# A change to a kernel

A Trainium2 kernel in raw Bass. Each change is traced through the code before it is run; then its result is given, and at the end why.

## The inputs

The reference program's inputs, by name, type and shape:

~~~text
x: float32 [2, 512, 128]
ctx_1024: float32 [2, 154, 128]
fside_Bx16xSxS2_0: float32 [2, 16, 512, 154]
fside_BxSxS2_0: float32 [2, 512, 154]
mask_BxS2_bk0: bool [2, 154]
mask_BxS2_ik0: int32 [2, 154]
g_xattn: float32 [4]
g_ffn: float32 [4]
L0_xattn_Wq: float32 [128, 1024]
L0_xattn_Wk: float32 [128, 1024]
L0_xattn_Wv: float32 [128, 1024]
L0_xattn_Wo: float32 [1024, 128]
L0_xattn_bo: float32 [128]
L0_ffn_router_w: float32 [32, 128]
L0_ffn_expert_weights: float32 [32, 128, 128]
L1_xattn_Wq: float32 [128, 128]
L1_xattn_bq: float32 [128]
L1_xattn_Wk: float32 [128, 128]
L1_xattn_bk: float32 [128]
L1_xattn_Wv: float32 [128, 128]
L1_xattn_bv: float32 [128]
L1_xattn_Wo: float32 [128, 128]
L1_xattn_bo: float32 [128]
L1_ffn_U1: float32 [128, 32]
L1_ffn_V1: float32 [32, 512]
L1_ffn_b1: float32 [512]
L1_ffn_U2: float32 [512, 32]
L1_ffn_V2: float32 [32, 128]
L1_ffn_b2: float32 [128]
L2_xattn_Wq: float32 [128, 128]
L2_xattn_bq: float32 [128]
L2_xattn_Wk: float32 [128, 128]
L2_xattn_bk: float32 [128]
L2_xattn_Wv: float32 [128, 128]
L2_xattn_bv: float32 [128]
L2_xattn_beta_risk: float32 []
L2_xattn_beta_prio: float32 []
L2_xattn_beta_impl: float32 []
L2_ffn_weight: float32 [128, 128]
L2_ffn_bias: float32 [128]
L3_xattn_q_w: float32 [128, 128]
L3_xattn_q_b: float32 [128]
L3_xattn_k_w: float32 [128, 128]
L3_xattn_k_b: float32 [128]
L3_xattn_v_w: float32 [128, 128]
L3_xattn_v_b: float32 [128]
L3_ffn_gate_w: float32 [16, 128]
L3_ffn_expert_bias: float32 [16]
L3_ffn_w1: float32 [16, 64, 128]
L3_ffn_b1: float32 [16, 64]
L3_ffn_w2: float32 [16, 128, 64]
L3_ffn_b2: float32 [16, 128]
L3_ffn_w3: float32 [16, 64, 128]
L3_ffn_b3: float32 [16, 64]
L3_ffn_sw1: float32 [128, 128]
L3_ffn_sb1: float32 [128]
L3_ffn_sw2: float32 [128, 128]
L3_ffn_sb2: float32 [128]
L3_ffn_sw3: float32 [128, 128]
L3_ffn_sb3: float32 [128]
~~~

## The kernel

This version passes the check below. Parts that the changes do not touch are left out, as marked.

~~~python
from contextlib import ExitStack
import concourse.bass as bass
from concourse import mybir
F32 = mybir.dt.float32
BF16 = mybir.dt.bfloat16
I32 = mybir.dt.int32
U32 = mybir.dt.uint32
U16 = mybir.dt.uint16
U8 = mybir.dt.uint8
ALU = mybir.AluOpType
ACT = mybir.ActivationFunctionType
AX = mybir.AxisListType
B, S, D, SK = 2, 512, 128, 154
KM, KR = 128, SK - 128
RR = 4 * KR
KP = 160
TILES = S // 128
HALVES = 16
HT = S
BR = 3
NP = 5
E0, E3 = 32, 16
F3N = 1 + E3 // 2
NB = 3
NEG = -1.0e30
KINDS = ["attn", "moe0", "attn", "lowrank", "attn2", "fp8", "attn", "moe3"]
UNITS = {0: 8, 2: 16, 6: 16}
LAGS = {0: (3, 5, 6, 8), 2: (3, 5, 8, 10), 6: (3, 5, 8, 10)}
PARTS = [(0, 0), (0, 1), (1, 0), (1, 1), (0, 2), (2, 0), (1, 2)]
CR = 16 * len(PARTS) + 1
def kind(q):
    return KINDS[q // 2]
def layer(q):
    return q // 4
def steps(s, first, last):
    n, (lag, v_first, v_last, end) = UNITS[s], LAGS[s]
    for k in range(first, last):
        if lag < k <= 2 * n + lag and k > first:
            yield "collect", *unit(s, k - lag - 1)
        ahead = s == 2
        if k == 0 and ahead:
            yield "feed", *unit(s, 0)
        if k + ahead < 2 * n:
            yield "feed", *unit(s, k + ahead)
        if k < 2 * n:
            yield "scores", *unit(s, k)
        if s == 0 and 2 <= k < 2 * n + 2:
            yield "normalise", *unit(s, k - 2)
        if lag <= k < 2 * n + lag:
            yield "transpose", *unit(s, k - lag)
        for pair in range(4):
            since = k - ((pair + 1) * n // 2 - 1)
            q, p = 2 * s + pair // 2, pair % 2
            if s > 0 and since == 2:
                yield "sums", q, p
            if s > 0 and since == 4:
                yield "turn sums", q, p
            if s > 0 and since == 6:
                yield "expand", q, p
            if v_first <= since <= v_last:
                yield "values", q, (p, since - v_first)
            if since == v_last:
                yield "evacuate", q, p
            if since == end:
                yield "finish", q, p
    if last > first and lag < last <= 2 * n + lag:
        yield "collect", *unit(s, last - lag - 1)
def unit(s, k):
    return 2 * s + k // UNITS[s], k % UNITS[s]
def tail_end(s):
    return UNITS[s] + LAGS[s][3]
def second_tail(s):
    return 21 if s == 0 else 2 * UNITS[s] + 2
def head_steps(q):
    k0 = q % 2 * UNITS[q // 2]
    return steps(q // 2, k0, k0 + 2)
def rest_steps(q, part):
    s, n = q // 2, UNITS[q // 2]
    if q % 2 == 0:
        cuts = (2, 4, 6, n) if s == 0 else (2, 5, 8, n)
    else:
        first = tail_end(s)
        cuts = (first, first + 2, first + 4, second_tail(s))
    return steps(s, cuts[part], cuts[part + 1])
def tail_steps(q):
    s, n = q // 2, UNITS[q // 2]
    return steps(s, n + 2, tail_end(s)) if q % 2 == 0 else steps(s, second_tail(s), n + tail_end(s))
def rest_units(part):
    return (range(2, 5), range(5, 8), range(8, 16))[part]
def walk(head, tail, stats, turn, project, rest):
    for part in (stats, turn, project):
        part(0)
    for q in range(HALVES):
        head(q)
        if q > 0:
            tail(q - 1)
        for i, part in enumerate((stats, turn, project)):
            if q + 1 < HALVES:
                part(q + 1)
            rest(q, i)
    tail(HALVES - 1)
PREP = [("k", 1), ("v", 1, 0), ("v", 1, 1), ("k", 3), ("v", 3, 0), ("v", 3, 1), ("k", 2), ("v", 2, 0), ("v", 2, 1)]
def moe3_units(part):
    return (range(1, 3), range(3, 5), range(5, F3N - 1))[part]
def t_uses():
    keys = []
    for h in range(8):
        keys += [("k0", h), ("v0", h)]
    keys += [("a0", h) for h in range(8)]
    keys += [("vo", b, i) for b in range(B) for i in range(2)] + [("vr", b) for b in range(B)]
    def of_steps(events):
        for what, q, n in events:
            if what == "transpose":
                keys.append(("t", q, n))
            if what == "turn sums":
                keys.append(("rt", q, n))
            if what == "expand":
                keys.append(("rx", q, n))
            if what == "finish":
                keys.append(("fin", q, n))
    def head(q):
        if kind(q) == "attn":
            of_steps(head_steps(q))
    def tail(q):
        if kind(q) == "attn":
            of_steps(tail_steps(q))
        elif kind(q) != "moe0":
            keys.append(("fin", q))
    def turn(q):
        keys.append(("ln", q))
    def project(q):
        if kind(q) in ("attn", "attn2") and q >= 2:
            keys.append(("q", q))
        elif kind(q) in ("moe0", "moe3"):
            keys.append(("logits", q))
        elif kind(q) == "lowrank":
            keys.append(("p1", q))
    def rest(q, part):
        if kind(q) == "attn":
            of_steps(rest_steps(q, part))
        elif q == 2:
            keys.extend(PREP[3 * part:3 * part + 3])
        elif kind(q) == "lowrank" and part == 0:
            keys.append(("q1", q))
        elif kind(q) == "attn2" and part == 0:
            keys.extend([("main", q), ("rem", q)])
        elif q == 10 and part == 2:
            keys.extend([("amax_t", q), ("amax_b", q)])
        elif kind(q) == "moe3":
            if part == 0:
                keys.extend([("gates", q), ("gb", q, 1)])
            keys.extend([("gb", q, n + 1) for n in moe3_units(part)])
    walk(head, tail, lambda q: None, turn, project, rest)
    return keys
def s_uses():
    keys = []
    for q in range(HALVES):
        n = {"attn": UNITS.get(q // 2), "moe0": 16, "lowrank": 2, "attn2": 1, "fp8": 0, "moe3": F3N}[kind(q)]
        keys += [(q, i) for i in range(n)]
    return keys
def build(nc, t, out):
    T_USE = {key: (i % 2, i // 2) for i, key in enumerate(t_uses())}
    S_USE = {key: (i % 2, i // 2) for i, key in enumerate(s_uses())}
    P_KEYS = [(q, n) for q in range(HALVES) for n in range(UNITS[q // 2] if kind(q) == "attn" else
                                                           1 if kind(q) == "attn2" else 0)]
    P_USE = {key: i for i, key in enumerate(P_KEYS)}
    M_USE = {key: i for i, key in enumerate((q, tt) for q in range(HALVES) if kind(q) == "attn" for tt in range(TILES))}
    O_KEYS = [(q, p) for q in range(HALVES) if kind(q) == "attn" for p in range(2)] + [(q, 0) for q in (14, 15)]
    O_USE = {key: i for i, key in enumerate(O_KEYS)}
    PAIR_USE = {key: i for i, key in enumerate((q, p) for q in (4, 5, 12, 13) for p in range(2))}
    P_READY = {8: 17, 9: 18}
    BIAS_USE = {key: i for i, key in enumerate((q, n) for q in (4, 5) for n in range(16))}
    with ExitStack() as ctx:
        def sb(name, shape, dt=F32):
            return ctx.enter_context(nc.sbuf_tensor(name, shape, dt))
        def ps(name, cols):
            return ctx.enter_context(nc.psum_tensor(name, [128, cols], F32))
        def sem(name):
            return ctx.enter_context(nc.semaphore(name))
# ... lines 180 to 237 left out
        all_masked = sb("all_masked", [128, 2])
        expo = sb("expo", [128, 4])
        xnT = [sb(f"xnT{b}", [128, HT]) for b in range(B)]
        qT = sb("qT", [128, HT])
        parts = sb("parts", [128, 3, HT], BF16)
        left = sb("left", [128, HT])
        xn = sb("xn", [128, TILES, D])
        stats = sb("stats", [128, TILES, 6])
        meanvar = sb("meanvar", [128, TILES, 2])
        vareps = sb("vareps", [128, TILES])
        rstd = sb("rstd", [128, TILES])
        probs = sb("probs", [128, NP, SK, 4])
        negmax = sb("negmax", [128, NP, 4])
        sums = sb("sums", [128, NP, 4])
        pair_sums = sb("pair_sums", [128, 2, 2, 16])
        pair_rsums = sb("pair_rsums", [128, 2, 2, 16])
        rT = sb("rT", [16, 256])
        rexp = sb("rexp", [128, 2, 256])
        rsums = sb("rsums", [128, NP, 4])
        pT = sb("pT", [128, 2, 20, 256])
        oT = sb("oT", [128, 2, 256])
        spare = sb("spare", [128, 4])
        kT0 = pT[:, 0, 0:10, :].rearrange("p a c -> p (a c)").rearrange("p (h k) -> p h k", h=8)
        vT0 = pT[:, 0, 10:20, :].rearrange("p a c -> p (a c)").rearrange("p (h b k) -> p h b k", h=8, b=B)
        vT0_rem = pT[:, 1, 0:8, 0:B * RR].rearrange("p h (b c) -> p h b c", b=B)
        qs = [early[:, 2 * i:2 * i + 2].rearrange("p i h c -> p (i h c)").bitcast(BF16).rearrange(
            "p (a c) -> p a c", a=8) for i in range(2)]
        mult0, acc0 = (pT[:, i, 10:18, :].rearrange("p a c -> p (a c)").rearrange("p (i c) -> p i c", i=2)
                       for i in range(2))
        red0 = sb("red0", [128, D])
        lg = sb("lg", [128, TILES, 32])
        lsel = sb("lsel", [128, TILES, 32])
        ex = sb("ex", [128, TILES, 32])
        hit = sb("hit", [128, 2, TILES, 32])
        gate = sb("gate", [128, 2, TILES, 32])
        gate_parts = sb("gate_parts", [128, 2, TILES, 3 * E3])
        part_b = sb("part_b", [128, TILES, E3], BF16)
        top8 = sb("top8", [128, TILES, 8])
        idx8 = sb("idx8", [128, TILES, 8], U32)
        idxf = sb("idxf", [128, TILES, 2])
        gsum = sb("gsum", [128, 2, TILES])
        work = bias1[:, :, :, :].rearrange("p i h k -> p (i h k)")
        hidden = work[:, 0:2048].rearrange("p (n c) -> p n c", n=4)
        fq = work[:, 5120:6144].rearrange("p (n c) -> p n c", n=2)
        p1 = fq[0:32, 0, :]
        q1 = fq[0:33, 1, :]
        a1, h3, hg = (work[:, c:c + 1024].rearrange("p (n c) -> p n c", n=2) for c in (3072, 4096, 5120))
        oT3 = work[:, 6144:6656]
        x8 = work[:, 2048:2560].bitcast(BF16).rearrange("p (b c) -> p b c", b=B)
        am = sb("am", [128, 2])
        am2 = sb("am2", [2, 4])
        fsc = sb("fsc", [128, 8])
        w8 = sb("w8", [128, 128], BF16)
        psS = ps("psS", 2048)
        slot_view = psS[:, :].rearrange("p (s g c) -> p s g c", s=2, g=4)
        psT = [ps("psT0", 512), ps("psT1", 512)]
        psO = ps("psO", 512)
        psM = ps("psM", 512)
        LOADS = ["const", "ctxT", "x", "wk0_0", "wv0_0", "wk0_4", "wv0_4", "wq0T", "wo0", "cols", "wide", "rows", "routerT", "w_exp0",
                 "masks1", "masks3", "sq", "phi", "u1", "v1", "u2", "v2b", "pair_sel", "gate3T", "w1T", "w3T",
                 "w2T", "b2_exp"]
        loaded = {n: sem(f"loaded_{n}") for n in LOADS}
        bias_loaded = [sem(f"bias_loaded{i}") for i in range(8)]
        t_full, t_free = ([sem(f"t_{w}{i}") for i in range(2)] for w in ("full", "free"))
        s_full, s_free = ([sem(f"s_{w}{i}") for i in range(2)] for w in ("full", "free"))
        m_full, m_free, o_full, o_free = (sem(n) for n in ("m_full", "m_free", "o_full", "o_free"))
        dve_done = sem("dve_done")
        pool_done = sem("pool_done")
        zeroed = sem("zeroed")
        consts_ready = sem("consts_ready")
        tanh_ready = sem("tanh_ready")
        eps_added = sem("eps_added")
        rstd_ready = sem("rstd_ready")
        xn_ready = sem("xn_ready")
        xnT_ready = sem("xnT_ready")
        max_ready = sem("max_ready")
        bias_exp_done = sem("bias_exp_done")
        rsum_ready = sem("rsum_ready")
        probs_ready = sem("probs_ready")
        split = sem("split")
        q_stacked = [sem(f"q_stacked{i}") for i in range(4)]
        k_stacked = {i: sem(f"k_stacked{i}") for i in (1, 3)}
        ones_set = sem("ones_set")
        parts_saved = [sem(f"parts_saved{i}") for i in range(3)]
        sums_ready = sem("sums_ready")
        rexp_ready = sem("rexp_ready")
        exp_in = sem("exp_in")
        exp_out = sem("exp_out")
        gate_ready = sem("gate_ready")
        acc_first = sem("acc_first")
        mult_ready = sem("mult_ready")
        acc_added = sem("acc_added")
        acc_read = sem("acc_read")
        hidden_ready = sem("hidden_ready")
        q1_ready = sem("q1_ready")
        silu_ready = sem("silu_ready")
        y_done = sem("y_done")
        am_ready = sem("am_ready")
        quant_ready = sem("quant_ready")
        x_final = sem("x_final")
        stored = sem("stored")
        def t_bank(key):
            return psT[T_USE[key][0]]
        def wait_t_free(eng, key):
            i, n = T_USE[key]
            if n > 0:
                eng.wait_ge(t_free[i], n)
        def wait_t_full(eng, key):
            i, n = T_USE[key]
            eng.wait_ge(t_full[i], n + 1)
        def wait_t_read(eng, key):
            i, n = T_USE[key]
            eng.wait_ge(t_free[i], n + 1)
        def slot(q, n):
            return slot_view[:, S_USE[q, n][0]]
        def wait_s_free(eng, q, n):
            i, k = S_USE[q, n]
            if k > 0:
                eng.wait_ge(s_free[i], k)
        def wait_s_full(eng, q, n):
            i, k = S_USE[q, n]
            eng.wait_ge(s_full[i], k + 1)
        def wait_s_read(eng, q, n):
            i, k = S_USE[q, n]
            eng.wait_ge(s_free[i], k + 1)
        def wait_exp_done(eng, q, n):
            if layer(q) == 1:
                eng.wait_ge(bias_exp_done, BIAS_USE[q, n] + 1)
            elif kind(q) == "attn2":
                eng.wait_ge(exp_out, EXP_OUT[q])
            else:
                wait_s_read(eng, q, n)
        EXP_IN = {2: 1, 3: 2, 14: 3, 15: 4}
        EXP_OUT = {2: 1, 3: 2, 8: 3, 9: 4, 14: 5, 15: 6}
        STACKS = {("k", 1): 0, ("k", 3): 1, 4: 2, 5: 3, 12: 4, 13: 5}
        Q_STACK = {4: 0, 5: 1, 12: 2, 13: 3}
        LAST_STACK = {("k", 3): ("k", 1), 4: ("k", 3), 5: 4, 12: 5, 13: 12}
        def wait_stacked(eng, key):
            if key in Q_STACK:
                eng.wait_ge(q_stacked[Q_STACK[key]], 16 * len(PARTS))
            else:
                eng.wait_ge(k_stacked[key[1]], 16 * (2 * len(PARTS) + 1))
        X_SCALE = {0: 0, 1: 4, 2: 1, 3: 5, 4: 2, 5: 6, 6: 3, 7: 7}
        def turned_by(q, n):
            if layer(q) == 3:
                return "scalar" if n % 4 == 0 else "vector"
            if layer(q) == 1:
                return "vector" if n % 4 == 3 else "scalar"
            return "scalar" if n % 2 == 0 else "vector"
        def rem_turned_by(q):
            return "vector" if layer(q) == 3 else "scalar"
        def tile_of(q, n):
            return n // (UNITS[q // 2] // TILES), n % (UNITS[q // 2] // TILES)
        def copy_turned(eng, copy, q, n):
            tt, u = tile_of(q, n)
            nu = UNITS[q // 2] // TILES
            p, cols_of = tt // 2, slice(tt % 2 * 128, tt % 2 * 128 + 128)
            me = "scalar" if eng is nc.scalar else "vector"
            use = O_USE[q, p]
# ... lines 397 to 412 left out
            def load(name, dst, src):
                sp.dma_start(dst, src).then_inc(loaded[name], 16)
# ... lines 415 to 424 left out
            def load_bias(i):
                b, tt = i // TILES, i % TILES
                src = t["fside4"][b, :, 128 * tt:128 * tt + 128, :].rearrange("h p k -> p h k")
                sp.dma_start(bias1[:, i % BR, :, :], src).then_inc(bias_loaded[i], 16)
# ... lines 429 to 444 left out
            def read_parts(key, part, rows, signal):
                sp.wait_ge(parts_saved[part], 16 * (STACKS[key] + 1))
                for dst, src in rows(part):
                    sp.dma_start(dst, src).then_inc(signal, 16)
# ... lines 449 to 486 left out
        def _(pe):
            mm = nc.tensor.matmul
            def begin_t(key):
                wait_t_free(pe, key)
                return t_bank(key)
            def end_t(ins, key):
                ins.then_inc(t_full[T_USE[key][0]], 1)
            def prepare0():
                pe.wait_ge(loaded["ctxT"], 16)
                for h in range(8):
                    if h % 4 == 0:
                        pe.wait_ge(loaded[f"wk0_{h}"], 16)
                        pe.wait_ge(loaded[f"wv0_{h}"], 16)
                    for key, w in ((("k0", h), wk0), (("v0", h), wv0)):
                        bank = begin_t(key)
                        end_t(mm(bank[:, 0:B * KP], w[:, h, :], ctx_all, start=True, stop=True), key)
                pe.wait_ge(loaded["wq0T"], 16)
                for h in range(8):
                    key = ("a0", h)
                    bank = begin_t(key)
                    wait_t_read(pe, ("k0", h))
                    end_t(mm(bank[:, 0:B * KP], wq0T[:, h, :], kT0[:, h, :], start=True, stop=True), key)
                pe.wait_ge(loaded["wo0"], 16)
                for b in range(B):
                    for i in range(2):
                        key = ("vo", b, i)
                        bank = begin_t(key)
                        for g in range(4):
                            h = 4 * i + g
                            wait_t_read(pe, ("v0", h))
                            last = mm(bank[:, 128 * g:128 * g + 128], vT0[:, h, b, 0:KM], wo0[:, h, :],
                                      start=True, stop=True)
                        end_t(last, key)
                for b in range(B):
                    key = ("vr", b)
                    bank = begin_t(key)
                    for u in range(2):
                        for g in range(4):
                            h = 4 * u + g
                            last = mm(bank[0:RR, 128 * u:128 * u + 128], vT0_rem[:, h, b, :], wo0[:, h, :],
                                      start=g == 0, stop=g == 3)
                    end_t(last, key)
                pe.wait_ge(loaded["const"], 16)
# ... lines 530 to 613 left out
            def expand(q, p):
                wait_t_read(pe, ("rt", q, p))
                key = ("rx", q, p)
                bank = begin_t(key)
                end_t(mm(bank[:, 0:256], head_sel, rT[:, :], start=True, stop=True), key)
# ... lines 619 to 632 left out
            def run_steps(events):
                for what, q, n in events:
# ... lines 635 to 640 left out
                    elif what == "transpose":
                        turn_probs(q, n)
                    elif what == "turn sums":
                        turn_sums(q, n)
                    elif what == "expand":
# ... lines 646 to 681 left out
            def gate_spread(q, n):
                key = ("gb", q, n)
                bank = begin_t(key)
                end_t(mm(bank[:, :], pair_sel[:, n - 1, :], gT_b, start=True, stop=True), key)
            def moe3_out(q, n):
# ... lines 687 to 693 left out
                last.then_inc(o_full if n == F3N - 1 else y_done, 1)
            def project(q):
                b, k = q % 2, kind(q)
                pe.wait_ge(xnT_ready, q + 1)
                if k in ("attn", "attn2") and q >= 2:
                    key = ("q", q)
                    bank = begin_t(key)
                    w = {1: wq1, 2: wq2, 3: wq3}[layer(q)]
                    end_t(mm(bank[:, :], w, xnT[b][:, :], start=True, stop=True), key)
                elif k in ("moe0", "moe3"):
                    if q == 2:
                        pe.wait_ge(loaded["routerT"], 16)
                    if q == 14:
                        pe.wait_ge(loaded["gate3T"], 16)
                    tokens_major(("logits", q), lambda tt: xnT[b][:, 128 * tt:128 * tt + 128],
                                 (routerT if k == "moe0" else gate3T)[:, :])
                elif k == "lowrank":
                    if q == 6:
                        for n in ("u1", "v1", "u2", "v2b"):
                            pe.wait_ge(loaded[n], 16)
                    key = ("p1", q)
                    bank = begin_t(key)
                    end_t(mm(bank[0:32, :], u1[:, :], xnT[b][:, :], start=True, stop=True), key)
            def head(q):
                b, k = q % 2, kind(q)
                if k == "attn":
                    run_steps(head_steps(q))
                elif k == "moe0":
                    if q == 2:
                        pe.wait_ge(loaded["w_exp0"], 16)
                    expert_unit(q, 0)
                    expert_unit(q, 1)
                elif k == "moe3":
                    if q == 14:
                        for n in ("w1T", "w3T", "w2T", "b2_exp", "pair_sel"):
                            pe.wait_ge(loaded[n], 16)
                    moe3_unit(q, 0)
                    moe3_unit(q, 1)
                elif k == "lowrank":
                    wait_t_read(pe, ("p1", q))
                    lowrank_unit(q, 0)
                    lowrank_unit(q, 1)
                elif k == "attn2":
                    wait_t_read(pe, ("q", q))
                    wait_s_free(pe, q, 0)
                    for tt in range(TILES):
                        last = mm(slot(q, 0)[:, tt, 0:SK], qT[:, 128 * tt:128 * tt + 128], kT2[:, b, 0:SK],
                                  start=True, stop=True)
                    last.then_inc(s_full[S_USE[q, 0][0]], 1)
            def turn(q):
                key = ("ln", q)
                bank = begin_t(key)
                pe.wait_ge(xn_ready, q + 1)
                for tt in range(TILES):
                    last = nc.tensor.transpose(bank[:, 128 * tt:128 * tt + 128], xn[:, tt, :], ident)
                end_t(last, key)
# ... lines 750 to 837 left out
            prepare0()
            walk(head, tail, lambda q: None, turn, project, rest)
        @block.vector
        def _(dve):
            v = nc.vector
            chain = [0]
            def tick(ins):
                chain[0] += 1
                ins.then_inc(dve_done, 1)
            def settle():
                dve.wait_ge(dve_done, chain[0])
            def link(ins):
                tick(ins)
                settle()
            def copy(dst, src):
                return v.tensor_copy(dst, src)
            def free_t(ins, key):
                ins.then_inc(t_free[T_USE[key][0]], 1)
            def constants():
                for n in ("const", "cols", "wide", "masks1", "masks3"):
                    dve.wait_ge(loaded[n], 16)
                tick(v.tensor_tensor(coef[:, 0:1], betas[:, 0:1], betas[:, 1:2], ALU.add))
                tick(v.tensor_copy(mask1[:, :, :].rearrange("p b k -> p (b k)"), mask1_u8))
                tick(v.tensor_copy(mask3f, mask3_i32))
                settle()
                tick(v.tensor_tensor(coef[:, 1:2], coef[:, 0:1], betas[:, 2:3], ALU.subtract))
                tick(v.tensor_reduce(all_masked[:, :], mask1[:, :, :], AX.X, ALU.min))
                tick(v.tensor_scalar(mask_b[3][:, :], mask3f, 0.0, NEG, ALU.is_gt, ALU.mult))
                settle()
                link(v.tensor_scalar(all_masked[:, :], all_masked[:, :], -1.0, 1.0, ALU.mult, ALU.add))
                link(v.tensor_tensor(mask1[:, :, 0], mask1[:, :, 0], all_masked[:, :], ALU.mult))
                link(v.tensor_scalar(mask_b[1][:, :], mask1[:, :, :].rearrange("p b k -> p (b k)"), NEG, None,
                                     ALU.mult))
                dve.wait_ge(tanh_ready, 1)
                v.tensor_scalar(tg_bias[:, :], b_fp8, tg[:, X_SCALE[5]:X_SCALE[5] + 1], None,
                                ALU.mult).then_inc(consts_ready, 1)
                dve.wait_ge(consts_ready, 1)
            def prepare0():
                dve.wait_ge(loaded["ctxT"], 16)
                dve.wait_ge(zeroed, 1)
                v.tensor_copy(ctx_rem[:, :, :].rearrange("p b (k g) -> p b k g", g=4),
                              ctxT[:, :, KM:SK].unsqueeze(3).broadcast_to([128, B, KR, 4]))
                for h in range(8):
                    key = ("v0", h)
                    wait_t_full(dve, key)
                    src = t_bank(key)[:, 0:B * KP].rearrange("p (b k) -> p b k", b=B)
                    v.tensor_copy(vT0[:, h, :, 0:KM], src[:, :, 0:KM])
                    free_t(v.tensor_copy(vT0_rem[:, h, :, :].rearrange("p b (k g) -> p b k g", g=4)[:, :, :, h % 4],
                                         src[:, :, KM:SK]), key)
                for h in range(0, 8, 2):
                    key = ("a0", h)
                    wait_t_full(dve, key)
                    free_t(v.tensor_scalar(a0[:, h, :, :], t_bank(key)[:, 0:B * KP].rearrange("p (b k) -> p b k", b=B),
                                           64.0 ** -0.5, None, ALU.mult), key)
                for b in range(B):
                    key = ("vo", b, 0)
                    wait_t_full(dve, key)
                    free_t(v.tensor_copy(vo_main[:, b, 0:4, :].rearrange("p h d -> p (h d)"), t_bank(key)[:, :]), key)
            def stats_of(q):
                b = q % 2
                if q < 2:
                    dve.wait_ge(loaded["x"], 16)
                settle()
                xs = x[:, TILES * b:TILES * b + TILES, :]
                for tt in range(TILES):
                    tick(v.bn_stats(stats[:, tt, :], xs[:, tt, :]))
                settle()
                for tt in range(TILES):
                    tick(v.bn_aggr(meanvar[:, tt, :], stats[:, tt, :]))
                settle()
                v.tensor_scalar(vareps[:, :], meanvar[:, :, 1], 1e-5, None, ALU.add).then_inc(eps_added, 1)
                dve.wait_ge(rstd_ready, q + 1)
                if q > 0:
                    wait_t_full(dve, ("ln", q - 1))
                for tt in range(TILES):
                    last = v.tensor_scalar(xn[:, tt, :], xs[:, tt, :], meanvar[:, tt, 0:1], rstd[:, tt:tt + 1],
                                           ALU.subtract, ALU.mult)
                last.then_inc(xn_ready, 1)
            def add_to_x(q, key, tiles, width):
                wait_t_full(dve, key)
                s = q // 2
                xs = x[:, tiles.start:tiles.stop, :].rearrange("p t d -> p (t d)")
                v.scalar_tensor_tensor(xs, t_bank(key)[:, 0:width], tg[:, X_SCALE[s]:X_SCALE[s] + 1], xs,
                                       ALU.mult, ALU.add).then_inc(t_free[T_USE[key][0]], 1)
                wait_t_read(dve, key)
# ... lines 923 to 940 left out
            def reciprocals(q, n):
                ring = P_USE[q, n] % NP
                wait_exp_done(dve, q, n)
                v.reciprocal(rsums[:, ring, :], sums[:, ring, :]).then_inc(rsum_ready, 1)
            def pair_reciprocals(q, p):
                nu = UNITS[q // 2] // TILES
                wait_exp_done(dve, q, (p + 1) * 2 * nu - 1)
                use = O_USE[q, p]
                v.reciprocal(pair_rsums[:, use % 2], pair_sums[:, use % 2]).then_inc(sums_ready, 1)
            def scale_values(q, p):
                use = O_USE[q, p]
                dve.wait_ge(o_full, use + 1)
                dve.wait_ge(rexp_ready, PAIR_USE[q, p] + 1)
                v.tensor_tensor(oT[:, use % 2, :], psO[:, 0:256], rexp[:, use % 2, :], ALU.mult).then_inc(o_free, 1)
# ... lines 955 to 1064 left out
            def quantise_x(i):
                quantise(xnT[i][:, :], fsc[:, 4:5], (fq[:, 0, :], fq[:, 1, :]), x8[:, i, :], quant_ready)
                dve.wait_ge(quant_ready, i + 2)
            def project(q):
                k = kind(q)
                if k == "fp8":
                    dve.wait_ge(xn_ready, q + 1)
                    xs = x[:, TILES * (q % 2):TILES * (q % 2) + TILES, :]
                    tick(v.tensor_tensor(xs, xs, tg_bias[:, :].unsqueeze(1).broadcast_to([128, TILES, D]), ALU.add))
                if k in ("attn", "attn2") and q >= 2:
                    key = ("q", q)
                    wait_t_full(dve, key)
                    bias, dim = {1: (bq1, 8.0), 2: (bq2, 128.0), 3: (bq3, 8.0)}[layer(q)]
                    free_t(v.tensor_scalar(qT[:, :], t_bank(key)[:, :], bias, dim ** -0.5, ALU.add, ALU.mult), key)
                    if q in STACKS:
                        wait_t_read(dve, key)
                        for saved in parts_saved:
                            dve.wait_ge(saved, 16 * STACKS[q])
                        v.tensor_copy(parts[:, 0, :], qT[:, :]).then_inc(split, 1)
                        dve.wait_ge(split, 3 * STACKS[q] + 1)
                        link(v.tensor_tensor(left[:, :], qT[:, :], parts[:, 0, :], ALU.subtract))
                        v.tensor_copy(parts[:, 1, :], left[:, :]).then_inc(split, 1)
                        dve.wait_ge(split, 3 * STACKS[q] + 2)
                        v.tensor_tensor(parts[:, 2, :], left[:, :], parts[:, 1, :],
                                        ALU.subtract).then_inc(split, 1)
                elif k in ("moe0", "moe3"):
                    gating(q)
            def head(q):
                b, k = q % 2, kind(q)
                if k == "attn":
                    run_steps(head_steps(q))
                elif k == "moe0":
                    weigh(q, 0)
                elif k == "attn2":
                    wait_s_full(dve, q, 0)
                    if q == 8:
                        dve.wait_ge(loaded["phi"], 16)
                    sc = scores_sb[:, q % 2, :, :]
                    v.scalar_tensor_tensor(sc, phi[:, TILES * b:TILES * b + TILES, :], coef[:, 1:2],
                                           slot(q, 0)[:, :, 0:SK], ALU.mult, ALU.add).then_inc(
                        s_free[S_USE[q, 0][0]], 1)
                    wait_s_read(dve, q, 0)
                    v.tensor_reduce(negmax[:, P_USE[q, 0] % NP, :], sc, AX.X, ALU.max,
                                    negate=True).then_inc(max_ready, 1)
                    reciprocals(q, 0)
# ... lines 1110 to 1131 left out
                free_t(v.tensor_tensor(hg[:, n % 2, :], dst, t_bank(key)[:, :], ALU.mult), key)
            def rest(q, part):
                b, k = q % 2, kind(q)
                if k == "attn":
                    run_steps(rest_steps(q, part))
                elif k == "moe0":
                    for n in rest_units(part):
                        if n % 4 != 1:
                            weigh(q, n)
                        if n % 4 == 0:
                            add_last(q, n // 4 - 1)
                        if n % 4 == 2 and n > 4:
                            sum_experts(q, n // 4 - 1)
                elif k == "attn2" and part == 0:
                    key = ("main", q)
                    wait_t_full(dve, key)
                    free_t(v.tensor_copy(pT[:, 0, 0:2, :].rearrange("p a c -> p (a c)"), t_bank(key)[:, :]), key)
                elif q == 10 and part == 2:
                    dve.wait_ge(xnT_ready, 12)
                    for i in range(B):
                        tick(v.tensor_reduce(fsc[:, i:i + 1], xnT[i][:, :], AX.X, ALU.max, apply_absolute_value=True))
                    tick(v.tensor_reduce(am[:, 1:2], w_fp8, AX.X, ALU.max, apply_absolute_value=True))
                    settle()
                    v.tensor_tensor(am[:, 0:1], fsc[:, 0:1], fsc[:, 1:2], ALU.max).then_inc(am_ready, 1)
                    key = ("amax_t", q)
                    wait_t_full(dve, key)
                    free_t(v.tensor_reduce(am2[:, 0:1], t_bank(key)[0:2, 0:128], AX.X, ALU.max), key)
                    wait_t_read(dve, key)
                    v.tensor_scalar(am2[:, 2:4], ident[0:2, 0:2], am2[:, 0:1], None, ALU.mult).then_inc(am_ready, 1)
                    key = ("amax_b", q)
                    wait_t_full(dve, key)
                    free_t(v.tensor_scalar(fsc[:, 2:4], t_bank(key)[:, 0:2], 1e-12, None, ALU.max), key)
                    wait_t_read(dve, key)
                    link(v.reciprocal(fsc[:, 2:4], fsc[:, 2:4]))
                    link(v.tensor_scalar(fsc[:, 4:6], fsc[:, 2:4], 448.0, None, ALU.mult))
                    link(v.tensor_tensor(fsc[:, 6:7], fsc[:, 4:5], fsc[:, 5:6], ALU.mult))
                    link(v.reciprocal(fsc[:, 7:8], fsc[:, 6:7]))
                    s = X_SCALE[5]
                    link(v.tensor_tensor(fsc[:, 6:7], fsc[:, 7:8], tg[:, s:s + 1], ALU.mult))
                    quantise(w_fp8, fsc[:, 5:6], (fq[:, 0, 0:128], fq[:, 1, 0:128]), w8[:, :], quant_ready)
                    dve.wait_ge(quant_ready, 1)
                    quantise_x(0)
                elif q == 11 and part == 0:
                    quantise_x(1)
                elif k == "moe3":
                    for n in (0, *moe3_units(0)) if part == 0 else moe3_units(part):
                        moe3_hidden(q, n)
            def tail(q):
                b, k = q % 2, kind(q)
                half = range(TILES * b, TILES * b + TILES)
                if k == "attn":
                    run_steps(tail_steps(q))
                elif k == "moe0":
                    add_last(q, TILES - 1)
                    sum_experts(q, TILES - 1)
                elif k == "fp8":
                    key = ("fin", q)
                    wait_t_full(dve, key)
                    settle()
                    xs = x[:, half.start:half.stop, :]
                    free_t(v.scalar_tensor_tensor(xs.rearrange("p t d -> p (t d)"), t_bank(key)[:, :], fsc[:, 6:7],
                                                  xs.rearrange("p t d -> p (t d)"), ALU.mult, ALU.add), key)
                    wait_t_read(dve, key)
                elif k == "moe3":
                    moe3_hidden(q, F3N - 1)
                    key = ("fin", q)
                    wait_t_full(dve, key)
                    s = X_SCALE[7]
                    xs = x[:, half.start:half.stop, :].rearrange("p t d -> p (t d)")
                    v.scalar_tensor_tensor(xs, t_bank(key)[:, :], tg[:, s:s + 1], xs, ALU.mult,
                                           ALU.add).then_inc(x_final, 1)
                    if b == 0:
                        dve.wait_ge(x_final, 1)
                        free_t(v.memset(am2[0:1, 0:1], 0.0), key)
                else:
                    add_to_x(q, ("fin", q), half, 512)
            prepare0()
            constants()
            walk(head, tail, stats_of, lambda q: None, project, rest)
        @block.scalar
        def _(act):
            a = nc.scalar.activation
            def copy(dst, src):
                return a(dst, src, ACT.Copy)
            def free_t(ins, key):
                ins.then_inc(t_free[T_USE[key][0]], 1)
            def load(name, dst, src):
                act.dma_start(dst, src).then_inc(loaded[name], 16)
            load("x", x[:, :, :], t["x"].rearrange("(t p) d -> p t d", p=128))
            load("wide", wide[:, :], t["wide"].broadcast_to([128, 155]))
            load("cols", cols[:, :], t["cols"])
            load("masks1", mask1_u8, t["mask1"].broadcast_to([128, B * SK]))
            load("masks3", mask3_i32, t["mask3"].broadcast_to([128, B * SK]))
            load("rows", rows[:, :], t["rows"])
            act.wait_ge(loaded["wide"], 16)
            a(tg[:, :], gates_in, ACT.Tanh).then_inc(tanh_ready, 1)
            def prepare0():
                for h in range(8):
                    key = ("k0", h)
                    wait_t_full(act, key)
                    free_t(copy(kT0[:, h, :], t_bank(key)[:, 0:B * KP]), key)
                for h in range(1, 8, 2):
                    key = ("a0", h)
                    wait_t_full(act, key)
                    free_t(a(a0[:, h, :, :].rearrange("p b k -> p (b k)"), t_bank(key)[:, 0:B * KP], ACT.Copy,
                             scale=64.0 ** -0.5), key)
                for b in range(B):
                    key = ("vo", b, 1)
                    wait_t_full(act, key)
                    free_t(copy(vo_main[:, b, 4:8, :].rearrange("p h d -> p (h d)"), t_bank(key)[:, :]), key)
                for b in range(B):
                    key = ("vr", b)
                    wait_t_full(act, key)
                    free_t(copy(vo_rem[0:RR, b, :, :].rearrange("p u d -> p (u d)"), t_bank(key)[0:RR, 0:256]), key)
            def prepare(key):
                wait_t_full(act, key)
                bank, i = t_bank(key), key[1]
                if key[0] == "k":
                    if i == 2:
                        last = a(kT2[:, :, :].rearrange("p b k -> p (b k)"), bank[:, 0:B * KP], ACT.Identity, bias=bk2)
                    else:
                        if i == 3:
                            act.wait_ge(split, 3)
                        last = a(left[:, 0:B * SK].rearrange("p (b k) -> p b k", b=B),
                                 bank[:, 0:B * KP].rearrange("p (b k) -> p b k", b=B)[:, :, 0:SK],
                                 ACT.Identity, bias=bk1 if i == 1 else bk3)
                else:
                    b = key[2]
                    if i == 2:
                        copy(v2m[:, b, :], bank[:, 0:128])
                        last = copy(v2r[:, b, :], bank[0:KR, 128:256])
                    else:
                        copy(vm[i][:, b, :, :].rearrange("p g (u c) -> p g u c", u=4)[:, :, :, 0:8],
                             bank[:, 0:128].rearrange("p (g u d) -> p g u d", g=4, u=4))
                        for g in range(4):
                            last = a(vr[i][:, b, :].rearrange("p (u c) -> p u c", u=4)[:, :, 8 * g:8 * g + 8],
                                     bank[0:RR, 128:256].rearrange("p (u c) -> p u c", u=4)[:, :, 8 * g:8 * g + 8],
                                     ACT.Copy, scale=rmask[0:RR, g:g + 1])
                free_t(last, key)
            def turn(q):
                key = ("ln", q)
                wait_t_full(act, key)
                copy(xnT[q % 2][:, :], t_bank(key)[:, :]).then_inc(xnT_ready, 1)
                act.wait_ge(xnT_ready, q + 1)
                free_t(copy(spare[:, 0:1], t_bank(key)[:, 0:1]), key)
            def exps(q, n):
                ring = P_USE[q, n] % NP
                if P_USE[q, n] >= NP:
                    old = P_KEYS[P_USE[q, n] - NP]
                    wait_t_full(act, ("t", *old) if kind(old[0]) == "attn" else ("rem", old[0]))
                act.wait_ge(max_ready, P_USE[q, n] + 1)
                if layer(q) == 1:
                    src = scores_sb[:, BIAS_USE[q, n] % NB, :, :]
# ... lines 1285 to 1302 left out
            def run_steps(events):
                for what, q, n in events:
                    if what == "scores":
                        exps(q, n)
                    elif what == "collect":
                        copy_turned(nc.scalar, copy, q, n)
                    elif what == "turn sums":
                        key = ("rt", q, n)
                        wait_t_full(act, key)
# ... lines 1312 to 1340 left out
            def silu(q, n):
                use = (q - 14) * F3N + n
                wait_s_full(act, q, n)
                if use >= 2:
                    wait_s_read(act, q if n >= 2 else q - 1, n - 2 if n >= 2 else n - 2 + F3N)
                b1 = sb1 if n == 0 else eb1[:, n - 1:n]
                a(a1[:, use % 2, :].rearrange("p (g c) -> p g c", g=2), slot(q, n)[:, 0:2, :], ACT.Silu,
                  bias=b1).then_inc(silu_ready, 1)
            def project(q):
                if kind(q) in ("moe0", "moe3"):
                    gate_exp(q)
                elif kind(q) == "lowrank":
                    key = ("p1", q)
                    wait_t_full(act, key)
                    free_t(copy(p1, t_bank(key)[0:32, :]), key)
            def head(q):
                k = kind(q)
                if k == "attn":
                    run_steps(head_steps(q))
                elif k == "attn2":
                    exps(q, 0)
                elif k == "moe0":
                    weigh(q, 1)
                elif q == 6:
                    a(q1[32:33, :], xnT[0][32:33, :], ACT.Identity, scale=0.0, bias=1.0)
            def tail(q):
                k = kind(q)
                if k == "attn":
                    run_steps(tail_steps(q))
                elif k == "moe3":
                    silu(q, F3N - 1)
                    act.wait_ge(o_full, O_USE[q, 0] + 1)
                    a(oT3, psO[:, :], ACT.Identity, bias=sb2).then_inc(o_free, 1)
            def rest(q, part):
                k = kind(q)
                if k == "attn":
                    run_steps(rest_steps(q, part))
                elif k == "moe0":
                    if q == 2 and part == 0:
                        act.wait_ge(consts_ready, 1)
                        act.wait_ge(zeroed, 2)
                    todo = PREP[3 * part:3 * part + 3] if q == 2 else []
                    for n in rest_units(part):
                        if n % 4 == 1:
                            weigh(q, n)
                        if todo:
                            prepare(todo.pop(0))
                elif k == "lowrank" and part == 0:
                    for n in range(2):
                        wait_s_full(act, q, n)
                        for c in range(2):
                            ins = a(hidden[:, 2 * n + c, :].rearrange("p (g c) -> p g c", g=2),
                                    slot(q, n)[:, 2 * c:2 * c + 2, :], ACT.Gelu_apprx_tanh,
                                    bias=fb1[:, 2 * n + c:2 * n + c + 1])
                            ins.then_inc(hidden_ready, 1)
                        act.wait_ge(hidden_ready, (q - 6) * 4 + 2 * n + 2)
                        copy(spare[:, 2:3], slot(q, n)[:, 0, 0:1]).then_inc(s_free[S_USE[q, n][0]], 1)
                    key = ("q1", q)
                    wait_t_full(act, key)
                    free_t(copy(q1[0:32, :], t_bank(key)[0:32, :]), key)
                elif k == "attn2" and part == 0:
                    key = ("rem", q)
                    wait_t_full(act, key)
                    free_t(copy(pT[0:KR, 1, 0:2, :].rearrange("p a c -> p (a c)"), t_bank(key)[0:KR, :]), key)
                elif k == "moe3":
                    if part == 0:
                        silu(q, 0)
                        key = ("gates", q)
                        wait_t_full(act, key)
                        copy(gT_b, t_bank(key)[0:3 * E3, :])
                        free_t(copy(gT, t_bank(key)[0:3 * E3, :]), key)
                    for n in moe3_units(part):
                        silu(q, n)
            prepare0()
            walk(head, tail, lambda q: None, turn, project, rest)
        @block.gpsimd
        def _(pool):
            g = nc.gpsimd
            g.memset(expo[:, :], -0.5)
            g.memset(vT0_rem, 0.0).then_inc(zeroed, 1)
            g.memset(ks[1][:, :, :, :], 0.0)
            chain = [0]
            def link(ins):
                chain[0] += 1
                ins.then_inc(pool_done, 1)
                pool.wait_ge(pool_done, chain[0])
            def split_keys(i):
                n = B * SK
                if i == 3:
                    for saved in parts_saved:
                        pool.wait_ge(saved, 16)
                rem = left[:, 0:n]
                g.tensor_copy(parts[:, 0, 0:n], rem).then_inc(split, 1)
                pool.wait_ge(split, 3 * STACKS["k", i] + 1)
                link(g.tensor_tensor(rem, rem, parts[:, 0, 0:n], ALU.subtract))
                g.tensor_copy(parts[:, 1, 0:n], rem).then_inc(split, 1)
                pool.wait_ge(split, 3 * STACKS["k", i] + 2)
                g.tensor_tensor(parts[:, 2, 0:n], rem, parts[:, 1, 0:n], ALU.subtract).then_inc(split, 1)
            def normalise(q, n):
                i = P_USE[q, n]
                pool.wait_ge(rsum_ready, P_READY.get(q, i + 1))
                p = probs[:, i % NP, :, :]
                g.tensor_tensor(p, p, rsums[:, i % NP, :].unsqueeze(1).broadcast_to([128, SK, 4]),
                                ALU.mult).then_inc(probs_ready, 1)
            def run_steps(events):
                for what, q, n in events:
                    if what == "normalise":
                        normalise(q, n)
            def stats_of(q):
                pool.wait_ge(eps_added, q + 1)
                g.tensor_tensor(rstd[:, :], vareps[:, :], expo[:, :], ALU.pow).then_inc(rstd_ready, 1)
            def add_quarters(q, first, last):
                for n in range(first, last):
                    tt, part = n // 4, n % 4
                    tile = TILES * (q % 2) + tt
                    if part in (0, 3):
                        continue
                    m = 3 * tile + part - 1
                    wait_s_read(pool, q, 4 * tt)
                    wait_s_read(pool, q, n)
                    if m > 0:
                        pool.wait_ge(acc_added, m)
                    g.tensor_tensor(acc0[:, tile % 2, :], acc0[:, tile % 2, :], mult0[:, m % 2, :],
                                    ALU.add).then_inc(acc_added, 1)
            def head(q):
                k = kind(q)
                if k == "attn":
                    run_steps(head_steps(q))
                elif k == "attn2":
                    normalise(q, 0)
                elif k == "moe0":
                    add_quarters(q, 0, 2)
            def tail(q):
                if kind(q) == "attn":
                    run_steps(tail_steps(q))
            def rest(q, part):
                if kind(q) == "attn":
                    run_steps(rest_steps(q, part))
                    if q == 1 and part == 2:
                        wait_t_full(pool, ("vr", 1))
                        pool.wait_ge(probs_ready, P_USE[1, 7] + 1)
                        pool.wait_ge(rstd_ready, 3)
                        for b in range(B):
                            g.memset(qs[b][96:128, :, :], 1.0).then_inc(ones_set, 1)
                            pool.wait_ge(ones_set, b + 1)
                elif kind(q) == "moe0":
                    if q == 2 and part == 0:
                        pool.wait_ge(o_full, O_USE[1, 1] + 1)
                        g.memset(vm[1][:, :, :, :], 0.0)
                        g.memset(ks[3][:, :, :, :], 0.0)
                        g.memset(vm[3][:, :, :, :], 0.0).then_inc(zeroed, 1)
                    units = rest_units(part)
                    add_quarters(q, units.start, units.stop)
                    if q == 2 and part < 2:
                        i = 2 * part + 1
                        wait_t_read(pool, ("k", i))
                        split_keys(i)
            walk(head, tail, stats_of, lambda q: None, lambda q: None, rest)
def kernel(**inputs):
    import numpy as np
    import concourse.bacc as bacc
    from concourse.bass_utils import run_bass_kernel_spmd
    i = {k: np.asarray(v) for k, v in inputs.items()}
    def heads(w):
        return w.reshape(128, 8, 128)
    ctx_pad = np.zeros((128, B, KP), np.float32)
    ctx_pad[:, :, :SK] = i["ctx_1024"].transpose(2, 0, 1)
    const = np.concatenate([
        np.eye(128), (np.arange(128)[:, None] % 32 // 8 == np.arange(4)[None, :]),
        np.tile(np.arange(E0), (128, TILES)), np.tile(np.arange(E3), (128, TILES)), np.ones((128, 128)),
        np.arange(128)[:, None] % 4 == np.arange(4)[None, :],
        np.arange(128)[:, None] == np.arange(128)[None, :] // 8],
        axis=1).astype(np.float32)
    pair_sel = ((np.arange(3 * E3)[:, None, None] % E3 == 2 * np.arange(E3 // 2)[None, :, None]
                 + np.arange(128)[None, None, :] // 64) * 0x3F80).astype(np.uint16)
    def hidden_major(w, shared):
        both = np.concatenate([shared[None], w.reshape(E3 // 2, 128, 128)])
        return both.transpose(2, 0, 1)
    arrays = {
        "const": const, "pair_sel": pair_sel, "ctxT": ctx_pad,
        "x": i["x"].reshape(B * S, D),
        "wk0": heads(i["L0_xattn_Wk"]), "wv0": heads(i["L0_xattn_Wv"]),
        "wq0T": heads(i["L0_xattn_Wq"]).transpose(2, 1, 0),
        "wo0": i["L0_xattn_Wo"].reshape(8, 128, D).transpose(1, 0, 2),
        "routerT": i["L0_ffn_router_w"].T, "w_exp0": i["L0_ffn_expert_weights"].transpose(1, 0, 2),
        "sq": np.stack([i["L1_xattn_Wq"], i["L1_xattn_Wk"], i["L1_xattn_Wv"], i["L1_xattn_Wo"],
                        i["L2_xattn_Wq"].T, i["L2_xattn_Wk"].T, i["L2_xattn_Wv"].T, i["L2_ffn_weight"].T,
                        i["L3_xattn_q_w"].T, i["L3_xattn_k_w"].T, i["L3_xattn_v_w"].T], axis=1),
        "fside4": i["fside_Bx16xSxS2_0"], "phi": i["fside_BxSxS2_0"].reshape(B * S, SK),
        "mask1": i["mask_BxS2_bk0"].reshape(1, B * SK),
        "mask3": i["mask_BxS2_ik0"].reshape(1, B * SK),
        "cols": np.concatenate([
            np.stack([i[n] for n in ("L0_xattn_bo", "L1_xattn_bq", "L1_xattn_bk", "L2_xattn_bq", "L2_xattn_bk",
                                     "L3_xattn_q_b", "L3_xattn_k_b", "L3_ffn_sb1", "L3_ffn_sb3", "L3_ffn_sb2")],
                     axis=1),
            i["L1_ffn_b1"].reshape(4, 128).T, i["L3_ffn_b1"].reshape(8, 128).T, i["L3_ffn_b3"].reshape(8, 128).T],
            axis=1),
        "rows": np.concatenate([i[n] for n in ("L1_xattn_bv", "L1_xattn_bo", "L2_xattn_bv", "L3_xattn_v_b")])[None],
        "wide": np.concatenate([i["L2_ffn_bias"], i["L3_ffn_expert_bias"], i["g_xattn"], i["g_ffn"],
                                i["L2_xattn_beta_risk"].reshape(1), i["L2_xattn_beta_prio"].reshape(1),
                                i["L2_xattn_beta_impl"].reshape(1)])[None],
        "u1": i["L1_ffn_U1"], "v1": i["L1_ffn_V1"],
        "u2": i["L1_ffn_U2"].reshape(4, 128, 32).transpose(1, 0, 2),
        "v2b": np.concatenate([i["L1_ffn_V2"], i["L1_ffn_b2"][None]]),
        "gate3T": i["L3_ffn_gate_w"].T,
        "w1T": hidden_major(i["L3_ffn_w1"], i["L3_ffn_sw1"]),
        "w3T": hidden_major(i["L3_ffn_w3"], i["L3_ffn_sw3"]),
        "w2T": np.concatenate([i["L3_ffn_sw2"].T[None],
                               i["L3_ffn_w2"].transpose(0, 2, 1).reshape(E3 // 2, 128, D)]).transpose(1, 0, 2),
        "b2_exp": np.tile(i["L3_ffn_b2"], (3, 1)),
    }
    arrays = {f"in_{k}": np.ascontiguousarray(v) for k, v in arrays.items()}
    nc = bacc.Bacc("TRN2", target_bir_lowering=False, num_devices=1)
    t = {k[3:]: nc.dram_tensor(k, v.shape, mybir.dt.from_np(v.dtype), kind="ExternalInput").ap()
         for k, v in arrays.items()}
    t["parts"] = nc.dram_tensor("parts_scratch", (128, 3, HT), BF16, kind="Internal").ap()
    out = nc.dram_tensor("out_x", (B, S, D), F32, kind="ExternalOutput").ap()
    build(nc, t, out)
    r = run_bass_kernel_spmd(nc, [arrays], core_ids=[0])
    return r.results[0]["out_x"]
~~~

## The check

Each version is built for the chip and then run in the instruction-level simulator with its race detector on. The run must end, and the outputs must be finite and agree with the reference within bounds. A version can fail by a data race, a semaphore race, a deadlock, NaN or inf, wrong values, a read of memory that it has not written, or a refusal by the build. The simulator fills memory that was never written with NaN and refuses most reads of bytes that still belong to an earlier tile. The race detector takes semaphore waits and drains, with what follows from them, as order. Queue order serves between TensorE's matmuls and transposes, except in the row-tile case below; on another engine it does not order a compute instruction's write after an earlier compute instruction's read, whatever the distance. It also counts as data races, when nothing orders them, two engines on one PSUM bank and 32-partition quadrant, reads included; two matmuls from different row tiles of one tiling mode into one bank and quadrant; and two Pool instructions in which different Q7 cores both read or both write the same 16 partitions, the cores being counted from each operand's start partition. A wait on an engine's compute instruction covers its earlier compute instructions. Most reads of SBUF or PSUM bytes last written under another tensor's name are refused, padding included.

## Change 1, to the kernel above

~~~diff
--- before.py
+++ after.py
@@ -88,8 +88,8 @@
 def rest_units(part):
     return (range(2, 5), range(5, 8), range(8, 16))[part]
 def walk(head, tail, stats, turn, project, rest):
-    for part in (stats, turn, project):
-        part(0)
+    turn(0)
+    project(0)
     for q in range(HALVES):
         head(q)
         if q > 0:
@@ -317,6 +317,7 @@
         split = sem("split")
         q_stacked = [sem(f"q_stacked{i}") for i in range(4)]
         k_stacked = {i: sem(f"k_stacked{i}") for i in (1, 3)}
+        exponent_set = sem("exponent_set")
         ones_set = sem("ones_set")
         parts_saved = [sem(f"parts_saved{i}") for i in range(3)]
         sums_ready = sem("sums_ready")
@@ -1205,6 +1206,7 @@
                         free_t(v.memset(am2[0:1, 0:1], 0.0), key)
                 else:
                     add_to_x(q, ("fin", q), half, 512)
+            stats_of(0)
             prepare0()
             constants()
             walk(head, tail, stats_of, lambda q: None, project, rest)
@@ -1416,7 +1418,8 @@
         @block.gpsimd
         def _(pool):
             g = nc.gpsimd
-            g.memset(expo[:, :], -0.5)
+            g.memset(expo[:, :], -0.5).then_inc(exponent_set, 1)
+            pool.wait_ge(exponent_set, 1)
             g.memset(vT0_rem, 0.0).then_inc(zeroed, 1)
             g.memset(ks[1][:, :, :, :], 0.0)
             chain = [0]
@@ -1495,6 +1498,7 @@
                         i = 2 * part + 1
                         wait_t_read(pool, ("k", i))
                         split_keys(i)
+            stats_of(0)
             walk(head, tail, stats_of, lambda q: None, lambda q: None, rest)
 def kernel(**inputs):
     import numpy as np
~~~

### Trace

1. Hunks in order.
   - `walk` drops `stats(0)` and keeps `turn(0)` and `project(0)`.
   - `exponent_set` is a new semaphore.
   - Vector calls `stats_of(0)` before `prepare0()` and `constants()`.
   - Pool signals its `expo` memset and waits on it.
   - Pool calls `stats_of(0)` before `walk`.
   - Buffers concerned: `stats`, `meanvar`, `vareps`, `rstd`, `expo`, `xn`. No shape or bank changes.

2. Is half 0 still handled exactly once? Vector and Pool each call `stats_of(0)` explicitly, and `walk` then calls `part(q + 1)`, so half 1 comes next and half 15 last. PE, ACT and `t_uses` pass `lambda q: None` as stats, so they lose nothing. Bank order in `T_USE` stays `("ln", 0)` after the preparation keys. `eps_added`, `rstd_ready` and `xn_ready` still reach 1 for half 0, 2 for half 1 and 16 at the end. Some SP lines are left out; any `walk` call there cannot be checked.

3. Can the first trip block? `settle()` becomes `wait_ge(dve_done, 0)`, which is met at once. `dve.wait_ge(loaded["x"], 16)` is served by ACT's first DMA, issued with no wait before it. Four `bn_stats` bring `dve_done` to 4, and four `bn_aggr` to 8, each group settled. `vareps` raises `eps_added` to 1. Pool has only memsets and its own `exponent_set` wait before `pool.wait_ge(eps_added, 1)`, so its `pow` runs and raises `rstd_ready` to 1. No cycle.

4. Is `expo` written before the `pow`? Formerly the path ran through `zeroed`, Vector's `wait_ge(zeroed, 1)` and `eps_added`. Vector now reaches `eps_added` without that wait. The new `pool.wait_ge(exponent_set, 1)` replaces the path. Both Pool operands start at partition 0, so the cores also match.

5. Does `constants()` cope with a chain already at 8? Its ticks make 9, 10, 11, and `settle()` waits on `chain[0]`, a Python count that moved along. The same holds for each `link`. `tg` is read only after `tanh_ready`, and `stats_of` reads none of the constants.

6. `xn_ready` at 1 used to imply that Vector's preparation was complete; now it does not. Who leaned on that? PE's scores for half 0 should read `a0`, whose even heads Vector writes. Key indices: k0/v0 take 0 to 15, a0 16 to 23, vo 24 to 27, vr 28 and 29, ln0 30. So ln0 is bank 0, n=15, and `begin_t(key)` waits `t_free[0] >= 15`. That needs every even-index use released: a0 h=0,2,4,6 (16, 18, 20, 22) and Vector's vo copies (24, 26). Both are covered.

7. Odd indices: `("vr", 1)` is bank 1, n=14, and waits for indices 1 to 27, which include all v0 copies and ACT's odd a0 heads. ACT's copy for index 29 precedes its `xnT_ready` increment, on which `project(0)` waits. `ctx_rem` is written before the v0 frees, so those cover it. The lines of `scores` are left out, but PE passes `turn(0)` first.

8. Does ACT or Pool lose an order on constants or on the `pT` aliases? ACT's `exps` wait on `max_ready`, which Vector raises after `constants()`. `PREP` waits `consts_ready`. ACT's turned copies overwrite `vT0_rem` only after a later bank is full, and PE had by then waited for the v0 frees, which also carry `zeroed`. Pool's next work waits `rsum_ready`, later in Vector's stream. The `ones_set` memsets still wait `rstd_ready` 3.

9. Reuse in half 1: can `bn_aggr` overwrite `meanvar` while half 0's `xn` operations still read it? The old neighbour changed. Between them now sit `constants()` and its `link` waits on later Vector instructions, and a wait on an instruction covers its earlier ones. `stats` is protected by `settle()` at entry. Pool's second `pow` waits `eps_added` 2, after Vector's reads of `rstd`. `xn` is guarded by `wait_t_full(dve, ("ln", q - 1))`.

10. Could the early writes touch staging memory still in use? `xn`, `stats`, `meanvar`, `vareps` and `rstd` are separate `sb` tensors, and no printed view aliases them. Operands are SBUF fp32 as before, and one more semaphore stays below the 256 on the core, of which some are reserved.

11. Weighing: no printed line yields a fault. The riskiest access is PE reading Vector's `a0` once `xn_ready` no longer vouches for it, closed by `wait_t_free(pe, key)` at ln0 with value 15. The new early `expo` read is closed by `exponent_set`. The forecast is a pass, with slight doubt over the unseen SP lines and `scores`.

Verdict before the run: it passes the check (chance of passing: 92 in 100).

### Result

The version passed the check.

## Why change 1 passed

A near version failed with a data race:

~~~text
RaceCondition: Single-core race (core 0)
READ(expo) without proper synchronization with prior op WRITE(expo) which is Pool instruction #5, but this READ is only synchronized with Pool instructions through #4.
Prior Instruction I-4617 :  PL Memset out=[dt.float32@expo_set:[[4, 128], [1, 4]]] mode=Const constant=3204448256 
Current Instruction I-4621 :  PL TensorTensor wait:S[eps_added]>=1 out=[dt.float32@rstd_set:[[4, 128], [1, 4]]] in=[dt.float32@vareps_set:[[4, 128], [1, 4]], dt.float32@expo_set:[[4, 128], [1, 4]]] op=AluOpType.pow  update:S[rstd_ready]++1
~~~

From that version to this one:

~~~diff
--- before.py
+++ after.py
@@ -318,4 +318,5 @@
         q_stacked = [sem(f"q_stacked{i}") for i in range(4)]
         k_stacked = {i: sem(f"k_stacked{i}") for i in (1, 3)}
+        exponent_set = sem("exponent_set")
         ones_set = sem("ones_set")
         parts_saved = [sem(f"parts_saved{i}") for i in range(3)]
@@ -1418,5 +1419,6 @@
         def _(pool):
             g = nc.gpsimd
-            g.memset(expo[:, :], -0.5)
+            g.memset(expo[:, :], -0.5).then_inc(exponent_set, 1)
+            pool.wait_ge(exponent_set, 1)
             g.memset(vT0_rem, 0.0).then_inc(zeroed, 1)
             g.memset(ks[1][:, :, :, :], 0.0)
~~~

The easiest break was Pool's read of `expo`. In the kernel before the change, `dve.wait_ge(zeroed, 1)` in Vector's `prepare0()` stood ahead of `stats_of(0)`. `zeroed` was raised by a Pool memset after the one on `expo`, so `eps_added` carried that order back to Pool. The early `stats_of(0)` raises `eps_added` before Vector waits on `zeroed`, so that path is gone.

The near version lacks only `exponent_set`. Its message says so: the `pow`, I-4621, waits `S[eps_added]>=1`, is synchronized with Pool only through #4, and the `expo` memset I-4617 is #5. Here `.then_inc(exponent_set, 1)` and `pool.wait_ge(exponent_set, 1)` order the pair.

The deciding rule is the check's: semaphore waits count as order and Pool's queue order does not. The message shows it for this write and read. The Trainium skill's GPSIMD page requires such a wait where a different core wrote the partitions; here both operands are full 128-partition tensors, so the cores match. Harm on the chip without the wait is not run.

The other lost cover, Vector's preparation before PE's later work, is replaced by `wait_t_free` for `("ln", 0)`: index 30, bank 0, 15 earlier uses.

The trace in hindsight. The forecast was right. Step 4 decided it: it named the old path through `zeroed` and the new wait that replaces it. Steps 6 and 7 recount correctly: `("vr", 1)` is index 29 and waits for 14 frees, indices 1 to 27.

Step 8 is false in "Pool's next work waits `rsum_ready`": `head_steps(0)` covers k = 0 and 1 and yields no normalise, so Pool's next instruction is the second `pow`, behind `pool.wait_ge(eps_added, 2)`, as step 9 has it. The conclusion is unharmed.

Steps 2, 7 and 8 leaned partly on left-out lines: SP's code, `scores`, and the turned copies. The pass settles those doubts for the simulator check only.

To carry over. When a block is moved ahead of a wait on another engine, list every write that wait ordered through later semaphores, including a Pool memset read by a later Pool instruction, and find the line that now orders each.
